# A change to a kernel

A Trainium2 kernel in raw Bass. Each change is traced through the code before it is run; then its result is given, and at the end why.

## The inputs

From the reference program:

~~~python
kernel_name = 'mk_xattn_ffn_d2_seqx_r4_2d2a1c'
~~~

The reference program's inputs, by name, type and shape:

~~~text
x: float32 [8, 256, 256]
ctx_1024: float32 [8, 256, 256]
L0_xattn_igate_w: float32 [8, 768]
L0_xattn_igate_b: float32 [8]
L0_xattn_fgate_w: float32 [8, 768]
L0_xattn_fgate_b: float32 [8]
L0_xattn_norm_w: float32 [256]
L0_ffn_Wg: float32 [256, 32]
L0_ffn_W1: float32 [32, 256, 128]
L0_ffn_W2: float32 [32, 128, 256]
L0_ffn_W3: float32 [32, 256, 128]
L0_ffn_Ws1: float32 [256, 256]
L0_ffn_Ws2: float32 [256, 256]
L0_ffn_Ws3: float32 [256, 256]
L1_xattn_pe: float32 [512, 64]
L1_xattn_W_in: float32 [256, 256]
L1_xattn_b_in: float32 [256]
L1_xattn_g_ln: float32 [256]
L1_xattn_beta_ln: float32 [256]
L1_xattn_Wp1: float32 [64, 320]
L1_xattn_bp1: float32 [320]
L1_xattn_Wp2: float32 [320, 256]
L1_xattn_bp2: float32 [256]
L1_xattn_a: float32 [1]
L1_xattn_g1: float32 [256]
L1_xattn_be1: float32 [256]
L1_xattn_W1a: float32 [256, 512]
L1_xattn_b1a: float32 [512]
L1_xattn_W1b: float32 [512, 256]
L1_xattn_b1b: float32 [256]
L1_xattn_g2: float32 [256]
L1_xattn_be2: float32 [256]
L1_xattn_W2a: float32 [256, 512]
L1_xattn_b2a: float32 [512]
L1_xattn_W2b: float32 [512, 256]
L1_xattn_b2b: float32 [256]
L1_ffn_w_router: float32 [256, 8]
L1_ffn_w_gating: float32 [256, 8]
L1_ffn_w_gate: float32 [8, 256, 1024]
L1_ffn_w_up: float32 [8, 256, 1024]
L1_ffn_w_down: float32 [8, 1024, 256]
~~~

## The kernel

This version passes the check below. Parts that the changes do not touch are left out, as marked.

~~~python
import concourse.bass as bass
from concourse import mybir
from contextlib import ExitStack
F32 = mybir.dt.float32
F32R = mybir.dt.float32r
BF16 = mybir.dt.bfloat16
U32 = mybir.dt.uint32
I32 = mybir.dt.int32
ALU = mybir.AluOpType
ACT = mybir.ActivationFunctionType
AXX = mybir.AxisListType.X
P = 128
B, SEQ, D = 8, 256, 256
NT = B * SEQ // P
NH, DH = 8, 32
E0, TOPK = 32, 4
# ... lines 17 to 19 left out
BLK = 512
UW = 3 * BLK
EPS = 1e-5
ARENA = 212800 // 64 * 64
U_FA, U_FB, U_L1 = 1, 3, 5
N_L1 = 32
TILES = B * SEQ * TOPK // P + E0
PAIRS = TILES // 2
EW = 3 * D
RING = 6
# ... lines 30 to 38 left out
def build(nc, dram, out_d):
    ctx = ExitStack()
    with ctx:
# ... lines 42 to 45 left out
        def at(name, shape, dt=F32, off=None):
            n = 2 if dt == BF16 else 4
            for s in shape[1:]:
                n *= s
            n = (n + 63) // 64 * 64
            if off is None:
                off = top[0]
                top[0] += n
            start[name], end[name] = off, off + n
            return nc.alloc_sbuf_tensor_at(name, shape, dt, offset=off)
        x = at("x", [P, NT, D])
        dcw = at("dcw", [P, NT, D])
        ya = at("ya", [P, NT, D])
        xn = at("xn", [P, NT, D])
        xTH = at("xTH", [P, 2, NT * P], F32R)
        xTL = at("xTL", [P, 2, NT * P], F32R)
        wS = at("wS", [P, 2, UW])
        wH = at("wH", [P, 2, UW], F32R)
        wL = at("wL", [P, 2, UW], F32R)
# ... lines 65 to 90 left out
        tilen = at("tilen", [P, TILES])
        rt = at("rt", [P, 4, E0])
# ... lines 93 to 98 left out
        etf = at("etf", [1, 2, TILES])
        words = at("words", [1, PAIRS + 4], I32)
        ptab = at("ptab", [1, E0], I32)
# ... lines 102 to 105 left out
        wg0L = at("wg0L", [P, 2, E0], F32R)
# ... lines 107 to 124 left out
        eS = at("eS", [P, 3, EW])
# ... lines 126 to 128 left out
        kT = at("kT", [P, 2, NT * P], F32, start["xTL"])
        qM = at("qM", [P, 12, SEQ], F32, start["wS"])
        gateW = at("gateW", [P, 4, B, P], F32, start["wH"])
# ... lines 132 to 142 left out
        MHL = at("MHL", [P, 256], F32R, end["ones"])
        id2 = at("id2", [P, 64], F32, end["MHL"])
        hC = at("hC", [P, B, 512], F32, start["xn"])
# ... lines 146 to 151 stand in the diff
        bT = at("bT", [P, 2, D], F32R, start["bcv"])
        oT = at("oT", [P, P], F32R, start["tri"])
        bf = at("bf", [P, 2, D], F32R, start["sc1"])
# ... lines 155 to 159 left out
        scA = at("scA", [P, NT], F32, end["u8"])
        ofA = at("ofA", [P, NT], F32, end["scA"])
        scN = at("scN", [P, 3, NT], F32, end["ofA"])
        ofN = at("ofN", [P, 3, NT], F32, end["scN"])
        assert end["fH"] <= end["eS"] and end["fL0"] <= end["xn"] and end["ofN"] <= end["sc2"] and end["oT"] <= end["tri"]
        eHL = at("eHL", [P, RING, 2, EW], F32R, start["wS"])
        assert end["eHL"] <= end["wL"]
        eFlat = eHL[:, :, :, :].rearrange("p r a c -> p (r a c)")
        xl = at("xl", [P, 4, 2, D], F32, start["ya"])
# ... lines 169 to 173 left out
        cmpt = at("cmpt", [1, TILES, E0], F32, start["dcw"])
        upf = at("upf", [1, PAIRS + 4], F32, end["cmpt"])
        downf = at("downf", [1, PAIRS + 4], F32, end["upf"])
        downw = at("downw", [1, PAIRS + 4], I32, end["downf"])
        lgT = at("lgT", [E0, NT * P], F32, start["vext"])
        yg = at("yg", [P, 4, TOPK, D], F32, start["vext"])
        assert end["yg"] <= end["vext"]
        zn = at("zn", [P, B, 2, D], F32, start["ya"])
        Zs = at("Zs", [P, 2, 4, 512], F32, start["wS"])
        FZ = at("FZ", [P, 4, FT], F32, end["Zs"])
        sS = at("sS", [P, UW], F32, start["wH"] + 4 * UW)
# ... lines 185 to 201 left out
        assert end["FZ"] <= start["sS"] and end["sL"] <= end["wL"] and end["WG"] <= end["hH"]
# ... lines 203 to 205 left out
        def sem(name):
            return ctx.enter_context(nc.semaphore(name))
        x_loaded = sem("x_loaded")
# ... lines 209 to 214 stand in the diff
        out_stored = sem("out_stored")
        var_done = sem("var_done")
        std_done = sem("std_done")
# ... lines 218 to 265 left out
        xT_copied = sem("xT_copied")
        xT_high = sem("xT_high")
        xT_low = sem("xT_low")
# ... lines 269 to 275 left out
        counts_done = sem("counts_done")
        cw_done = sem("cw_done")
        bias_ready = sem("bias_ready")
# ... lines 279 to 284 stand in the diff
        counts_read = sem("counts_read")
        slots_done = sem("slots_done")
        table_done = sem("table_done")
# ... lines 288 to 305 left out
        tile_done = sem("tile_done")
        gathered = [sem(f"gathered{i}") for i in range(4)]
        combined = sem("combined")
        w_high = sem("w_high")
        w_low = sem("w_low")
        up_done = sem("up_done")
# ... lines 312 to 329 left out
        def f32(ap):
            return ap.bitcast(F32)
        def blocks(t, slot, plain):
            v = t[:, slot, :].rearrange("p (a c) -> p a c", c=BLK)
            return v[:, 0:3:2, :] if plain else v
        @block.sync
        def _(sp):
            xv = dram["x"].rearrange("b (h p) d -> p (b h) d", p=P)
            cv = dram["ctx"].rearrange("b (h p) d -> p (b h) d", p=P)
            sp.dma_start(ident[:, :], dram["ident"]).then_inc(const_loaded, 16)
            sp.dma_start(x[:, :, :], xv).then_inc(x_loaded, 16)
            sp.dma_start(cx[:, :, :], cv).then_inc(ctx_loaded, 16)
            for t, n in ((gwt, "gw"), (gbias, "gbias"), (maskT, "maskT"), (bcv, "bcv"), (cols, "cols"), (iot, "iot"), (tilen, "tilen"),
                         (tri, "tri"), (wg0, "wg0"), (wg1, "wg1"), (alog, "alog"), (nl, "nl")):
                sp.dma_start(t[tuple(slice(None) for _ in t.shape)], dram[n]).then_inc(const_loaded, 16)
            def load(u, slot, src, plain=False):
                wait(sp, w_low, u - 1)
                sp.dma_start(blocks(wS, slot, plain), src.rearrange("p (a c) -> p a c", c=BLK)).then_inc(stage_loaded[slot], 16)
            sp.wait_ge(zero_done, 1)
            zv = xs_d.rearrange("(a p c) d -> a p (c d)", p=P, c=UW // D)
            for a in range(TILES * D // UW):
                sp.dma_start(zv[a], qM[:, 6:12, :].rearrange("p i c -> p (i c)")).then_inc(zeros_stored, 16)
            sp.wait_ge(gates_done, 1)
            sp.wait_ge(vext_done, 1)
            for t, n in ((FZ, "fz"), (FW, "fw"), (Win, "win"), (peT, "pet"), (Wp1, "wp1"), (Wp2, "wp2")):
                sp.dma_start(t[tuple(slice(None) for _ in t.shape)], dram[n]).then_inc(conv_loaded, 16)
            sp.wait_ge(pv_done, B * NH)
            sp.dma_start(GI[:, :, :], dram["gi"]).then_inc(inverse_loaded, 16)
            sp.wait_ge(zlin_done, B)
# ... lines 359 to 370 stand in the diff
            ov = out_d.rearrange("b (h p) d -> p (b h) d", p=P)
            for g in range(4):
                sp.wait_ge(evac_done, 4 * (M_L1 + 4 * N_L1) - 16 + 4 * (g + 1))
                sp.dma_start(ov[:, 4 * g:4 * g + 4, :], x[:, 4 * g:4 * g + 4, :]).then_inc(out_stored, 16)
            sp.wait_ge(out_stored, 64)
        @block.vector
        def _(dve):
            steps = [0]
            def link(ins):
                steps[0] += 1
                ins.then_inc(dve_step, 1)
                dve.wait_ge(dve_step, steps[0])
            lns = [0]
            def layernorm(src, dst, counted=False, between=None):
# ... lines 385 to 399 left out
                for n in range(NT):
                    dve.tensor_scalar(dst[:, n, :], src[:, n, :], mv[:, n, 0:1], rs[:, n:n + 1],
                                      ALU.subtract, ALU.mult).then_inc(norm_done, 1)
# ... lines 403 to 441 left out
            dve.tensor_copy(sel[:, :, :], id2[:, :].unsqueeze(2).to_broadcast([P, 64, P])).then_inc(sel_done, 1)
# ... lines 443 to 514 left out
            def split_gates():
# ... lines 516 to 518 left out
                dve.tensor_tensor(wg1L[:, :, :], wg1[:, :, :], f32(wg1H[:, :, :]), ALU.subtract).then_inc(gate_split, 1)
# ... lines 520 to 556 left out
            dve.tensor_tensor(sc0[:, :, :], lg, bc(m1, E0), ALU.subtract).then_inc(shifted_done, 1)
# ... lines 558 to 568 left out
            io = iot[:, :].unsqueeze(1).to_broadcast([P, NT, E0])
            link(dve.tensor_tensor(sc1[:, :, :], io, bc(ixf[:, :, 0], E0), ALU.is_equal))
            for k in range(1, TOPK):
                link(dve.tensor_tensor(sc2[:, :, :], io, bc(ixf[:, :, k], E0), ALU.is_equal))
# ... lines 573 to 579 left out
            link(dve.tensor_tensor(rt[:, 0, :], sc2[:, NT - 1, :], tot[:, NT - 1, :], ALU.add))
            dve.tensor_tensor(sc2[:, :, :], ps[:, 6, :].rearrange("p (n e) -> p n e", n=NT), sc2[:, :, :], ALU.add).then_inc(counts_read, 1)
            dve.wait_ge(counts_read, 1)
            link(dve.tensor_scalar(rt[:, 0, :], rt[:, 0, :], float(CAP), None, ALU.min))
            link(dve.tensor_scalar(cmp8[:, 0, :], tilen[:, 0:8], float(P), None, ALU.mult))
            link(dve.tensor_copy(cmp8[:, 1:E0, :], cmp8[:, 0:1, :].to_broadcast([P, E0 - 1, 8])))
            link(dve.tensor_tensor(cmp8[:, :, :], rt[:, 0, :].unsqueeze(2).to_broadcast([P, E0, 8]), cmp8[:, :, :], ALU.is_gt))
            link(dve.tensor_reduce(rt[:, 1, :], cmp8[:, :, :], AXX, ALU.add))
            link(dve.memset(rt[:, 0, :], 1.0))
            link(dve.tensor_tensor_scan(rt[:, 2, :], rt[:, 0, :], rt[:, 1, :], 0.0, ALU.mult, ALU.add))
            link(dve.tensor_tensor(rt[:, 3, :], rt[:, 2, :], rt[:, 1, :], ALU.subtract))
            link(dve.tensor_scalar(rt[:, 3, :], rt[:, 3, :], float(P), None, ALU.mult))
            link(dve.tensor_scalar(sc3[:, :, :], sc2[:, :, :], float(CAP), FAR, ALU.is_ge, ALU.mult))
            link(dve.tensor_tensor(sc2[:, :, :], sc2[:, :, :], sc3[:, :, :], ALU.add))
            link(dve.tensor_tensor(sc2[:, :, :], sc2[:, :, :], rt[:, 3:4, :].to_broadcast([P, NT, E0]), ALU.add))
            for k in range(TOPK):
                link(dve.tensor_tensor(sc1[:, :, :], io, bc(ixf[:, :, k], E0), ALU.is_equal))
                link(dve.tensor_tensor(sc1[:, :, :], sc1[:, :, :], sc2[:, :, :], ALU.mult))
                link(dve.tensor_reduce(slk[:, :, k], sc1[:, :, :], AXX, ALU.add))
                dve.tensor_copy(idS[:, :, k], slk[:, :, k]).then_inc(slots_done, 1)
            link(dve.tensor_scalar(okk[:, :, :], slk[:, :, :], 0.5 * FAR, None, ALU.is_lt))
# ... lines 601 to 639 stand in the diff
                fh = n % 2
                z = Zs[0:FT, n % 2, :, :].rearrange("p a (b d) -> p a b d", b=2)
                m = tv[0:FT, :, :].rearrange("p a (b d) -> p a b d", b=2)
                def w(first, step):
                    return WG[0:FT, 2 * first + fh:8:2 * step, :].unsqueeze(2).to_broadcast([FT, 4 // step, 2, D])
# ... lines 645 to 647 left out
                link(dve.tensor_tensor(tv[0:FT, 0::2, :], tv[0:FT, 0::2, :], tv[0:FT, 1::2, :], ALU.subtract))
# ... lines 649 to 655 left out
            def tile_low(q, b):
                dve.wait_ge(tT_high, q + 1)
                wait(dve, tU_done, q - 1)
                dve.tensor_tensor(hL[:, b, :], ps[:, b, :], f32(hH[:, b, :]), ALU.subtract).then_inc(tT_low, 1)
# ... lines 660 to 664 left out
            def hidden_low(q, b):
                dve.wait_ge(tH_high, q + 1)
                wait(dve, tile_done, pairs_done(q - 1))
                dve.tensor_tensor(rhL[:, b, :, :], ps[:, 4 + b, 0:D].rearrange("p (t c) -> p t c", t=2), f32(rhH[:, b, :, :]),
                                  ALU.subtract).then_inc(tH_low, 1)
            def tile_out(q, b, ring, stored):
                dve.wait_ge(tile_done, pairs_done(q + 1))
# ... lines 672 to 697 left out
            def combine(n):
                dve.wait_ge(gathered[n % 4], 64 * (n // 4 + 1))
                for k in range(TOPK):
                    last = dve.scalar_tensor_tensor(x[:, n, :], yg[:, n % 4, k, :], wk[:, n, k:k + 1], x[:, n, :], ALU.mult, ALU.add)
                    if k < TOPK - 1:
                        link(last)
                last.then_inc(combined, 1)
# ... lines 705 to 712 left out
            def scales(kind, src, g):
# ... lines 714 to 720 left out
                if kind == "A":
# ... lines 722 to 725 left out
                    dve.tensor_copy(scA[:, r], y8[:, 0:4])
                    dve.tensor_tensor(scN[:, j, r], y8[:, 0:4], y8[:, 4:8], ALU.mult)
                    link(dve.scalar_tensor_tensor(ofA[:, r], mv[:, r, 0], -1.0, y8[:, 0:4], ALU.mult, ALU.mult))
                    dve.tensor_tensor(ofN[:, j, r], ofA[:, r], y8[:, 4:8], ALU.mult).then_inc(scaled[kind], 1)
# ... lines 730 to 734 left out
            def turned_low(kind, g):
                for c in range(2):
                    dve.wait_ge(xT_copied, 8 + 2 * turn(kind, g) + c + 1)
                    src = ps[:, 2 + c, :] if kind == "L" else tF[:, c, :]
                    dve.tensor_tensor(xTL[:, c, g * 512:(g + 1) * 512], src, f32(xTH[:, c, g * 512:(g + 1) * 512]),
                                      ALU.subtract).then_inc(xT_low, 1)
            def ffn_low(kind, g, c):
                n = FIRST + 4 * BLOCKS.index((kind, g)) + c
                dve.wait_ge(silu_done, n + 1)
                dve.tensor_tensor(hL[:, n % 2, :], hF[:, n % 2, :], f32(hH[:, n % 2, :]), ALU.subtract).then_inc(h_low, 1)
            def block_out(kind, g):
                pos = BLOCKS.index((kind, g))
# ... lines 747 to 753 stand in the diff
                    acc = ps[:, 4 + 2 * (pos % 2) + t // 2, (t % 2) * D:(t % 2 + 1) * D]
                    dve.tensor_tensor(dst[:, 4 * g + t, :], acc, dst[:, 4 * g + t, :], ALU.add).then_inc(evac_done, 1)
                dve.wait_ge(evac_done, 4 * (M_FA + pos + 1))
                if kind == "A":
                    t = ya[:, 4 * g:4 * g + 4, :]
                    dve.tensor_tensor(t, t, dcw[:, 4 * g:4 * g + 4, :], ALU.mult).then_inc(block_added, 1)
                    dve.wait_ge(block_added, g + 1)
                    scales("B", ya, g)
# ... lines 762 to 764 left out
            link(dve.tensor_tensor(bh[:, :, :], bcv[:, 0:2, :], f32(bf[:, :, :]), ALU.subtract))
            link(dve.tensor_scalar(bh[:, :, :], bh[:, :, :], ident[:, 1:2], None, ALU.mult))
            link(dve.scalar_tensor_tensor(bT[:, :, :], f32(bf[:, :, :]), ident[:, 0:1], bh[:, :, :], ALU.mult, ALU.add))
            dve.tensor_tensor(oT[:, :], ident[:, 0:1].to_broadcast([P, P]), ident[:, 1:2].to_broadcast([P, P]), ALU.add).then_inc(bias_ready, 1)
            dve.wait_ge(bias_ready, 1)
            for n in range(4):
                combine(n)
            dve.wait_ge(combined, 4)
            scales("A", x, 0)
# ... lines 774 to 791 stand in the diff
                if g >= 1:
# ... lines 793 to 806 stand in the diff
            turned_low("B", 3)
            turned_low("L", 2)
            for c in range(4):
                ffn_low("B", 3, c)
# ... lines 811 to 814 left out
            smb = sm[:, :, :].unsqueeze(3).to_broadcast([P, NT, 2, E1])
            dve.wait_ge(logits_done, 2)
            link(dve.tensor_reduce(sm[:, :, :], l1, AXX, ALU.max))
            link(dve.tensor_tensor(s1, l1, smb, ALU.subtract))
            dve.tensor_scalar(s1[:, :, 1, :], s1[:, :, 1, :], 10.0, None, ALU.mult).then_inc(shifted_done, 1)
            dve.wait_ge(exp_done, 2)
            link(dve.tensor_reduce(sm[:, :, :], s1, AXX, ALU.add))
# ... lines 822 to 824 left out
            link(dve.tensor_reduce(sm2[:, :], sc1[:, :, 0:8], AXX, ALU.add))
# ... lines 826 to 831 left out
            def expert_step(it, local):
                n, b = it * 16 + (8 * U_L1 + local), local % 2
# ... lines 834 to 839 left out
            def expert_low(it, local):
                n, b = it * 16 + (8 * U_L1 + local), local % 2
                dve.wait_ge(h_high, n + 1 - PLAIN)
                dve.tensor_tensor(hL[:, b, :], hF[:, b, :], f32(hH[:, b, :]), ALU.subtract).then_inc(h_low, 1)
            def mixed(it, pair, half):
                m = it * 8 + (M_L1 + pair)
                dve.wait_ge(down_done, it * 16 + (8 * U_L1 + 2 * pair + 2))
# ... lines 847 to 866 left out
        def _(act):
# ... lines 868 to 876 left out
            def mix_copy(j, dst):
                act.wait_ge(mixT_done, j + 1)
                act.activation(dst, ps[:, j % 4, :], ACT.Identity).then_inc(mixT_copied, 1)
# ... lines 880 to 886 left out
            act.activation(rg[:, :], ps[:, 4, 0:256], ACT.Identity, bias=gbias[:, :]).then_inc(gates_copied, 1)
# ... lines 888 to 890 left out
            act.activation(r3[64:, :], r2[64:, :], ACT.Ln, bias=1.0).then_inc(softplus_done, 1)
            act.wait_ge(logf_done, 1)
            act.activation(rF[0:64, :], rF[64:, :], ACT.Copy).then_inc(logf_moved, 1)
# ... lines 894 to 902 left out
            for i in range(B * NH):
# ... lines 904 to 906 left out
                act.activation(Dm[:, i % 2, 256:384], ps[:, 2 + i % 2, 256:384], ACT.Exp, bias=aT[:, 1, i:i + 1]).then_inc(decay_done, 1)
# ... lines 908 to 913 left out
            act.activation(rstd[:, :, :, :], rstd[:, :, :, :], ACT.Exp, scale=-0.5).then_inc(head_rstd, 1)
            act.activation(ea[:, :], alog[:, :], ACT.Exp).then_inc(window_done, 1)
            act.wait_ge(window_done, 1)
            act.activation(wnd[:, :], nl[:, :], ACT.Exp, scale=ea[:, :]).then_inc(window_done, 1)
# ... lines 918 to 923 left out
            act.activation(ea[:, :], alog[:, :], ACT.Copy).then_inc(window_done, 1)
            act.wait_ge(filtF_done, 1)
            act.activation(WF[0:FT, :, :].rearrange("p e d -> p (e d)"), ps[0:FT, 0:4, :].rearrange("p a c -> p (a c)"),
                           ACT.Copy).then_inc(filtF_copied, 1)
            for g in range(4):
                deviation_group(g)
            def transposed(r, gain=None, offset=None, groups=range(4)):
                for j in range(2 * groups[0], 2 * groups[-1] + 2):
# ... lines 932 to 937 left out
                    else:
                        last = act.activation(tF[:, c, :], ps[:, j % 4, :], ACT.Identity,
                                              scale=cols[:, gain + c:gain + c + 1], bias=cols[:, offset + c:offset + c + 1])
                    last.then_inc(xT_copied, 1)
            def copy_logits(q, width):
                for g in range(4):
                    act.wait_ge(logitsT_done, 4 * q + g + 1)
                    act.activation(lgT[0:width, g * 512:(g + 1) * 512], ps[0:width, 4 + g, :], ACT.Copy).then_inc(logitsT_copied, 1)
            def split_high(u, slot, loaded, plain=False):
                act.wait_ge(stage_loaded[slot], loaded)
                wait(act, down_done, (u - 1) * 8)
                act.activation(blocks(wH, slot, plain), blocks(wS, slot, plain), ACT.Copy).then_inc(w_high, 1)
            def silu(n, b, muls):
                wait(act, mul_done, n - 1 - muls)
                act.wait_ge(up_done, n + 1)
# ... lines 953 to 958 left out
            act.wait_ge(stage_loaded[0], 16)
            act.activation(sH[:, :], sS[:, :], ACT.Copy).then_inc(w_high, 1)
            for i in range(8):
                silu(i, i % 2, 0)
            def inverse_copy(q):
                for h in range(2):
                    act.wait_ge(inv_done, 2 * (q + 1))
                    act.activation(dcw[:, 4 * q + h:4 * q + 4:2, :], ps[:, 4 + 2 * (q % 2) + h, :].rearrange("p (b d) -> p b d", b=2),
                                   ACT.Copy).then_inc(inv_copied, 1)
            def spectrum_copy(n):
                act.wait_ge(zF_done, n + 1)
                wait(act, prod_dve, n - 1)
                act.activation(Zs[0:FT, n % 2, :, :], ps[0:FT, 0:4, :], ACT.Copy).then_inc(zF_copied, 1)
            act.wait_ge(table_done, 1)
# ... lines 973 to 976 left out
            act.activation(WG[0:FT, :, :], WF[0:FT, :, :], ACT.Copy).then_inc(filter_moved, 1)
# ... lines 978 to 994 left out
            def tile_high(q, b):
                act.wait_ge(tT_done, q + 1)
                wait(act, tU_done, q - 1)
                act.activation(hH[:, b, :], ps[:, b, :], ACT.Copy).then_inc(tT_high, 1)
# ... lines 999 to 1002 left out
            def hidden_high(q, b):
                act.wait_ge(tHT_done, q + 1)
                wait(act, tile_done, pairs_done(q - 1))
                act.activation(rhH[:, b, :, :], ps[:, 4 + b, 0:D].rearrange("p (t c) -> p t c", t=2), ACT.Copy).then_inc(tH_high, 1)
# ... lines 1007 to 1009 left out
            act.wait_ge(table_done, 1)
# ... lines 1011 to 1028 left out
            with act.Fori(1, PAIRS // 4 - 1) as it:
                body(it)
            body(PAIRS // 4 - 1, last=True)
            store_pair(PAIRS - 2, 2)
            store_pair(PAIRS - 1, 3)
            def normalise(kind, g):
                src, dst = {"A": (x, xnA), "B": (ya, xnB), "L": (x, xnL)}[kind]
                j = "ABL".index(kind)
                act.wait_ge(scaled[kind], g + 1)
                if g:
# ... lines 1039 to 1048 stand in the diff
                for c in range(2):
                    act.wait_ge(xT_done, 8 + 2 * i + c + 1)
                    high = xTH[:, c, g * 512:(g + 1) * 512]
                    if kind == "L":
                        act.activation(high, ps[:, 2 + c, :], ACT.Identity).then_inc(xT_copied, 1)
                    else:
                        gain, offset = (0, 2) if kind == "A" else (4, 6)
                        scale, bias = cols[:, gain + c:gain + c + 1], cols[:, offset + c:offset + c + 1]
                        act.wait_ge(xT_low, 8 + 2 * older[-1] + c + 1 if older else 8)
                        act.activation(tF[:, c, :], ps[:, 2 + c, :], ACT.Identity, scale=scale, bias=bias)
                        act.activation(high, ps[:, 2 + c, :], ACT.Identity, scale=scale, bias=bias).then_inc(xT_copied, 1)
            def ffn_silu(kind, g, c):
                n = FIRST + 4 * BLOCKS.index((kind, g)) + c
                col = (8 if kind == "A" else 12) + c
                act.wait_ge(up_done, n + 1)
                wait_low(act, n - 1)
# ... lines 1065 to 1078 stand in the diff
                if g >= 1:
                    turned("B", g - 1)
                ffn_silu("A", g, 2)
# ... lines 1082 to 1087 stand in the diff
                normalise("B", g)
                if g >= 1:
                    ffn_silu("B", g - 1, 2)
# ... lines 1091 to 1106 stand in the diff
            act.wait_ge(shifted_done, 2)
            s1 = sc0[:, :, 0:16]
            act.activation(s1, s1, ACT.Exp).then_inc(exp_done, 1)
            def experts(it, last):
# ... lines 1111 to 1119 stand in the diff
        @block.gpsimd
        def _(pool):
            steps = [0]
            def link(ins):
                steps[0] += 1
                ins.then_inc(pool_step, 1)
                pool.wait_ge(pool_step, steps[0])
# ... lines 1127 to 1147 left out
            pool.wait_ge(zeros_stored, 16 * (TILES * D // UW))
            def rows_of(ap):
                return ap.rearrange("p s h -> p (s h)").unsqueeze(2).to_broadcast([P, 2 * NH, DH])
            mask_queries(range(10))
            for b in range(B):
# ... lines 1153 to 1155 left out
                pool.tensor_tensor(hc, hN[:, b % 2, :].rearrange("p (g d) -> p g d", d=DH), rows_of(mean[:, b % 2, :, :]),
                                   ALU.subtract).then_inc(head_centred, 1)
# ... lines 1158 to 1165 left out
            def low_parts(r, groups=range(4)):
                for j in range(2 * groups[0], 2 * groups[-1] + 2):
                    g, c = j // 2, j % 2
                    pool.wait_ge(xT_high, 8 * r + j + 1)
                    pool.tensor_tensor(xTL[:, c, g * 512:(g + 1) * 512], tF[:, j % 2, :],
                                       f32(xTH[:, c, g * 512:(g + 1) * 512]), ALU.subtract).then_inc(xT_low, 1)
            def add_bias(r, which, g):
                pool.wait_ge(norm_done, NT * (r + 1) + 4 * g + 4)
                t = ya[:, 4 * g:4 * g + 4, :]
                pool.tensor_tensor(t, t, bcv[:, which:which + 1, :].to_broadcast([P, 4, D]), ALU.add).then_inc(bias_added, 1)
            def split_low(u, slot, plain=False):
                pool.wait_ge(w_high, u + 1)
                pool.tensor_tensor(blocks(wL, slot, plain), blocks(wS, slot, plain), f32(blocks(wH, slot, plain)),
                                   ALU.subtract).then_inc(w_low, 1)
            def low(n, b):
                pool.wait_ge(h_high, n + 1)
                pool.tensor_tensor(hL[:, b, :], hF[:, b, :], f32(hH[:, b, :]), ALU.subtract).then_inc(h_low, 1)
            def split_expert(e):
                high, low_ = eHL[:, SLOT[e % RING], 0, :], eHL[:, SLOT[e % RING], 1, :]
                if e >= RING:
                    pool.wait_ge(tile_done, pool.value_load(ptab[0:1, e - RING:e - RING + 1], min_val=1, max_val=TILES + 1))
                pool.wait_ge(estage_loaded[e % 3], e // 3 * 16 + 16)
                pool.tensor_tensor(high, eS[:, e % 3, :], zcol[:, :].to_broadcast([P, EW]), ALU.add).then_inc(ew_high, 1)
                pool.wait_ge(ew_high, e + 1)
                pool.tensor_tensor(low_, eS[:, e % 3, :], f32(high), ALU.subtract).then_inc(ew_ready, 1)
            low_parts(0)
            pool.wait_ge(w_high, 1)
            pool.tensor_tensor(sL[:, :], sS[:, :], f32(sH[:, :]), ALU.subtract).then_inc(w_low, 1)
            pool.wait_ge(zeros_stored, 16 * (TILES * D // UW))
            def scatter(count):
                for _ in range(count):
# ... lines 1197 to 1199 left out
                    pool.indirect_dma_start(xs_d, bass.IndirectOffsetOnAxis(ap=idS[:, n, k:k + 1], axis=0), xn[:, n, :], None,
                                            bounds_check=TILES * P - 1, oob_is_err=False).then_inc(scattered, 16)
# ... lines 1202 to 1204 left out
            pool.wait_ge(table_done, 1)
            pool.wait_ge(evac_done, 4 * M_FA)
            for e in range(E0):
                if e == 3:
# ... lines 1209 to 1214 stand in the diff
            def gather(n):
                wait(pool, combined, n - 3)
                for k in range(TOPK):
                    pool.indirect_dma_start(yg[:, n % 4, k, :], None, ys_d, bass.IndirectOffsetOnAxis(ap=idG[:, n, k:k + 1], axis=0),
                                            bounds_check=TILES * P - 1, oob_is_err=False).then_inc(gathered[n % 4], 16)
            def add_residual(g):
                pool.wait_ge(block_added, g + 1)
                t = x[:, 4 * g:4 * g + 4, :]
                pool.tensor_tensor(t, t, ya[:, 4 * g:4 * g + 4, :], ALU.add).then_inc(residual_added, 1)
            def second_low(i):
                pool.wait_ge(w_high, 4 + i)
# ... lines 1226 to 1233 stand in the diff
                second_low(i)
            for g in range(4):
                if g:
# ... lines 1237 to 1241 left out
            split_low(U_L1, 1)
            def experts(it, last):
                split_low(it * 2 + (U_L1 + 1), 0)
                if not last:
                    split_low(it * 2 + (U_L1 + 2), 1)
# ... lines 1247 to 1250 left out
        def _(pe):
# ... lines 1252 to 1362 left out
            def up(n, local, u, slot, muls):
                g, c, b = local % 8 // 2, local % 2, local % 2
                if local % 8 == 0:
                    pe.wait_ge(w_low, u + 1)
# ... lines 1367 to 1377 left out
                last.then_inc(up_done, 1)
# ... lines 1379 to 1465 left out
            def tile_down(q, b, v):
# ... lines 1467 to 1469 left out
                for t in range(2):
# ... lines 1471 to 1474 left out
                    last.then_inc(tile_done, 1)
# ... lines 1476 to 1480 left out
            pe.sem_inc(tile_done, 1)
# ... lines 1482 to 1499 left out
            def turn(kind, g):
                i = TURNS.index((kind, g))
                src = {"A": xnA, "B": xnB, "L": xnL}[kind]
                pe.wait_ge(normed[kind], 4 * g + 4)
# ... lines 1504 to 1510 left out
            def ffn_up(kind, g, c):
                n = FIRST + 4 * BLOCKS.index((kind, g)) + c
                if c == 0:
                    pe.wait_ge(xT_low, 8 + 2 * TURNS.index((kind, g)) + 2)
                    pe.wait_ge(w_low, 3 if kind == "A" else 5)
# ... lines 1516 to 1526 left out
                last.then_inc(up_done, 1)
# ... lines 1528 to 1547 left out
            pe.wait_ge(tM_done, PAIRS)
            pe.wait_ge(tH_low, PAIRS)
            pe.wait_ge(tY_done, PAIRS)
# ... lines 1551 to 1607 left out
def constants(np):
# ... lines 1609 to 1627 left out
    return {"ident": np.eye(P).astype(f), "fz": forward(p).astype(f), "fw": fw.astype(f), "gi": gfull.astype(f),
            "maskT": mask, "tri": tri, "nl": nl.astype(f), "iot": np.tile(np.arange(E0), (P, 1)).astype(f),
            "tilen": np.tile(np.arange(TILES), (P, 1)).astype(f)}
def kernel(**inputs):
# ... lines 1632 to 1636 left out
    I = {k: np.asarray(v) for k, v in inputs.items()}
# ... lines 1638 to 1641 left out
    A = constants(np)
# ... lines 1643 to 1674 left out
    A = {k: np.ascontiguousarray(v) for k, v in A.items()}
    dram = {k: nc.dram_tensor("in_" + k, v.shape, mybir.dt.from_np(v.dtype), kind="ExternalInput").ap() for k, v in A.items()}
# ... lines 1677 to 1680 left out
~~~

## The check

Each version is built for the chip and then run in the instruction-level simulator with its race detector on. The run must end, and the outputs must be finite and agree with the reference within bounds. A version can fail by a data race, a semaphore race, a deadlock, NaN or inf, wrong values, a read of memory that it has not written, or a refusal by the build. The simulator fills memory that was never written with NaN and refuses most reads of bytes that still belong to an earlier tile.

## Change 1, to the kernel above

~~~diff
--- before.py
+++ after.py
@@ -146,6 +146,7 @@
         xnA = at("xnA", [P, 4, D], F32, start["xn"])
         xnB = at("xnB", [P, 4, D], F32, end["xnA"])
         xnL = at("xnL", [P, 4, D], F32, end["xnB"])
+        rawA = at("rawA", [P, 2, 2, BLK], F32, start["xTL"])
         fH = at("fH", [P, 2, 2, BLK], F32R, start["eS"])
         fL0 = at("fL0", [P, 2, BLK], F32R, end["xnL"])
         fL1 = at("fL1", [P, 2, BLK], F32R, start["sg"])
@@ -209,6 +210,7 @@
         ctx_loaded = sem("ctx_loaded")
         const_loaded = sem("const_loaded")
         conv_loaded = sem("conv_loaded")
+        first_loaded = sem("first_loaded")
         inverse_loaded = sem("inverse_loaded")
         filter_moved = sem("filter_moved")
         stage_loaded = [sem("stage0_loaded"), sem("stage1_loaded")]
@@ -279,6 +281,7 @@
         scaled = {k: sem("scaled" + k) for k in "ABL"}
         normed = {k: sem("normed" + k) for k in "ABL"}
         block_added = sem("block_added")
+        rows_made = sem("rows_made")
         residual_added = sem("residual_added")
         xs_d = nc.dram_tensor("slots_in", (TILES * P, D), F32, kind="Internal").ap()
         ys_d = nc.dram_tensor("slots_out", (TILES * P, D), F32, kind="Internal").ap()
@@ -359,12 +362,15 @@
             sp.dma_start(sS[:, :], dram["w0"][0]).then_inc(stage_loaded[0], 16)
             sp.wait_ge(zeros_stored, 16 * (TILES * D // UW))
             sp.wait_ge(filter_moved, 1)
+            sp.wait_ge(up_done, 8)
+            for i in range(2):
+                sp.dma_start(rawA[:, i, :, :], dram["wab"][i].rearrange("p (a c) -> p a c", c=BLK)).then_inc(first_loaded, 16)
             for e in range(E0):
                 wait(sp, ew_ready, e - 2)
                 sp.dma_start(eS[:, e % 3, :], dram["wr"][e]).then_inc(estage_loaded[e % 3], 16)
             sp.wait_ge(tile_done, TILES + 1)
-            for i in range(4):
-                load(U_FA + i, (U_FA + i) % 2, dram["wab"][i], plain=True)
+            for i in range(2):
+                sp.dma_start(blocks(wS, 1 - i, True), dram["wab"][2 + i].rearrange("p (a c) -> p a c", c=BLK)).then_inc(stage_loaded[1 - i], 16)
             with sp.Fori(0, N_L1 // 2) as it:
                 load(it * 2 + U_L1, 1, dram["w1"][bass.ds(it * 2, 1)].rearrange("a p c -> (a p) c"))
                 load(it * 2 + U_L1 + 1, 0, dram["w1"][bass.ds(it * 2 + 1, 1)].rearrange("a p c -> (a p) c"))
@@ -601,39 +607,47 @@
             dve.tensor_tensor(wk[:, :, :], mx8[:, :, 0:TOPK], okk[:, :, :], ALU.mult)
             link(dve.tensor_tensor(slk[:, :, :], slk[:, :, :], okk[:, :, :], ALU.mult))
             dve.tensor_copy(idG[:, :, :], slk[:, :, :]).then_inc(slots_done, 1)
-            link(dve.tensor_tensor(cmpt[:, :, :], rt[0:1, 2:3, :].to_broadcast([1, TILES, E0]),
-                                   tilen[0:1, :].unsqueeze(2).to_broadcast([1, TILES, E0]), ALU.is_le))
-            link(dve.tensor_reduce(etf[:, 0, :], cmpt[:, :, :], AXX, ALU.add))
-            link(dve.tensor_scalar(etf[:, 0, :], etf[:, 0, :], float(E0 - 1), None, ALU.min))
-            sixths = cmpt[:, :, 0:5]
-            link(dve.tensor_scalar(rt[0:1, 0, 0:5], tilen[0:1, 0:5], float(RING), float(RING), ALU.mult, ALU.add))
-            link(dve.tensor_tensor(sixths, etf[:, 0, :].unsqueeze(2).to_broadcast([1, TILES, 5]),
-                                   rt[0:1, 0:1, 0:5].to_broadcast([1, TILES, 5]), ALU.is_ge))
-            link(dve.tensor_reduce(etf[:, 1, :], sixths, AXX, ALU.add))
-            link(dve.scalar_tensor_tensor(etf[:, 1, :], etf[:, 1, :], -float(RING), etf[:, 0, :], ALU.mult, ALU.add))
-            back = cmpt[:, :, 5]
-            link(dve.tensor_scalar(back, etf[:, 1, :], 3.0, -6.0, ALU.is_ge, ALU.mult))
-            link(dve.tensor_tensor(etf[:, 1, :], etf[:, 1, :], back, ALU.add))
-            link(dve.tensor_scalar(etf[:, 1, :], etf[:, 1, :], 3.0, float(2 * EW // 256), ALU.add, ALU.mult))
-            link(dve.scalar_tensor_tensor(etf[:, 1, 0:PAIRS], etf[:, 1, 1::2], 32.0, etf[:, 1, 0::2], ALU.mult, ALU.add))
-            link(dve.memset(upf[:, :], 0.0))
-            link(dve.memset(downf[:, :], 0.0))
-            link(dve.tensor_scalar(upf[:, 3:3 + PAIRS], etf[:, 0, 1::2], 1.0, None, ALU.add))
-            link(dve.scalar_tensor_tensor(upf[:, 3:3 + PAIRS], etf[:, 1, 0:PAIRS], 256.0, upf[:, 3:3 + PAIRS], ALU.mult, ALU.add))
-            link(dve.tensor_copy(downf[:, 5:4 + PAIRS], etf[:, 1, 0:PAIRS - 1]))
-            link(dve.tensor_copy(downf[:, 0:1], etf[:, 1, PAIRS - 1:PAIRS]))
-            link(dve.tensor_copy(words[:, :], upf[:, :]))
-            link(dve.tensor_copy(downw[:, :], downf[:, :]))
-            link(dve.tensor_scalar(downw[:, :], downw[:, :], 18, None, ALU.logical_shift_left))
-            link(dve.tensor_scalar(rt[0:1, 3, :], rt[0:1, 2, :], 1.0, None, ALU.add))
-            dve.tensor_copy(ptab[:, :], rt[0:1, 3, :])
-            dve.tensor_tensor(words[:, :], words[:, :], downw[:, :], ALU.bitwise_or).then_inc(table_done, 1)
+            def table(part):
+                if part == 0:
+                    link(dve.tensor_tensor(cmpt[:, :, :], rt[0:1, 2:3, :].to_broadcast([1, TILES, E0]),
+                                           tilen[0:1, :].unsqueeze(2).to_broadcast([1, TILES, E0]), ALU.is_le))
+                if part == 1:
+                    link(dve.tensor_reduce(etf[:, 0, :], cmpt[:, :, :], AXX, ALU.add))
+                if part == 2:
+                    link(dve.tensor_scalar(etf[:, 0, :], etf[:, 0, :], float(E0 - 1), None, ALU.min))
+                    sixths = cmpt[:, :, 0:5]
+                    link(dve.tensor_scalar(rt[0:1, 0, 0:5], tilen[0:1, 0:5], float(RING), float(RING), ALU.mult, ALU.add))
+                    link(dve.tensor_tensor(sixths, etf[:, 0, :].unsqueeze(2).to_broadcast([1, TILES, 5]),
+                                           rt[0:1, 0:1, 0:5].to_broadcast([1, TILES, 5]), ALU.is_ge))
+                    link(dve.tensor_reduce(etf[:, 1, :], sixths, AXX, ALU.add))
+                    link(dve.scalar_tensor_tensor(etf[:, 1, :], etf[:, 1, :], -float(RING), etf[:, 0, :], ALU.mult, ALU.add))
+                if part == 3:
+                    back = cmpt[:, :, 5]
+                    link(dve.tensor_scalar(back, etf[:, 1, :], 3.0, -6.0, ALU.is_ge, ALU.mult))
+                    link(dve.tensor_tensor(etf[:, 1, :], etf[:, 1, :], back, ALU.add))
+                    link(dve.tensor_scalar(etf[:, 1, :], etf[:, 1, :], 3.0, float(2 * EW // 256), ALU.add, ALU.mult))
+                    link(dve.scalar_tensor_tensor(etf[:, 1, 0:PAIRS], etf[:, 1, 1::2], 32.0, etf[:, 1, 0::2], ALU.mult, ALU.add))
+                    link(dve.memset(upf[:, :], 0.0))
+                if part == 4:
+                    link(dve.memset(downf[:, :], 0.0))
+                    link(dve.tensor_scalar(upf[:, 3:3 + PAIRS], etf[:, 0, 1::2], 1.0, None, ALU.add))
+                    link(dve.scalar_tensor_tensor(upf[:, 3:3 + PAIRS], etf[:, 1, 0:PAIRS], 256.0, upf[:, 3:3 + PAIRS], ALU.mult, ALU.add))
+                    link(dve.tensor_copy(downf[:, 5:4 + PAIRS], etf[:, 1, 0:PAIRS - 1]))
+                    link(dve.tensor_copy(downf[:, 0:1], etf[:, 1, PAIRS - 1:PAIRS]))
+                    link(dve.tensor_copy(words[:, :], upf[:, :]))
+                    link(dve.tensor_copy(downw[:, :], downf[:, :]))
+                if part == 5:
+                    link(dve.tensor_scalar(downw[:, :], downw[:, :], 18, None, ALU.logical_shift_left))
+                    link(dve.tensor_scalar(rt[0:1, 3, :], rt[0:1, 2, :], 1.0, None, ALU.add))
+                    dve.tensor_copy(ptab[:, :], rt[0:1, 3, :])
+                    dve.tensor_tensor(words[:, :], words[:, :], downw[:, :], ALU.bitwise_or).then_inc(table_done, 1)
             for i in range(8):
                 step(i, i % 2, 0)
                 dve.wait_ge(h_high, i + 1)
                 dve.tensor_tensor(hL[:, i % 2, :], hF[:, i % 2, :], f32(hH[:, i % 2, :]), ALU.subtract).then_inc(shared_low, 1)
                 if i in (2, 4, 6):
                     evacuate(i // 2 - 1, i - 1, i // 2 - 1, (i // 2 - 1) % 2, x, None)
+                table(i)
             evacuate(3, 7, 3, 1, x, None)
             dve.wait_ge(filter_moved, 1)
             for n in range(8):
@@ -747,7 +761,7 @@
                 dst = ya if kind == "A" else x
                 dve.wait_ge(down_done, FIRST + 4 * pos + 4)
                 if kind == "A":
-                    dve.wait_ge(normed["A"], 4 * g + 4)
+                    dve.wait_ge(rows_made, 4 * g + 4)
                 else:
                     dve.wait_ge(residual_added, g + 1)
                 for t in range(4):
@@ -774,18 +788,20 @@
             turned_low("A", 0)
             for g in range(4):
                 later = [4 * g + 4 + t for t in range(4)] if g < 3 else []
-                if later:
-                    combine(later[0])
+                for n in later[0:2]:
+                    combine(n)
                 ffn_low("A", g, 0)
                 ffn_low("A", g, 1)
                 if g >= 1:
                     turned_low("B", g - 1)
-                if later:
-                    combine(later[1])
+                for n in later[2:3]:
+                    combine(n)
                 ffn_low("A", g, 2)
                 if g >= 2:
                     turned_low("L", g - 2)
                 ffn_low("A", g, 3)
+                for n in later[3:4]:
+                    combine(n)
                 if g >= 1:
                     ffn_low("B", g - 1, 0)
                 block_out("A", g)
@@ -793,14 +809,10 @@
                     ffn_low("B", g - 1, 1)
                     ffn_low("B", g - 1, 2)
                 if later:
-                    combine(later[2])
-                if g >= 1:
-                    ffn_low("B", g - 1, 3)
-                if later:
-                    combine(later[3])
                     dve.wait_ge(combined, 4 * g + 8)
                     scales("A", x, g + 1)
                 if g >= 1:
+                    ffn_low("B", g - 1, 3)
                     block_out("B", g - 1)
                 if later:
                     turned_low("A", g + 1)
@@ -1039,10 +1051,11 @@
                     act.wait_ge(xT_done, 8 + 2 * TURNS.index((kind, g - 1)) + 2)
                 for t in range(4):
                     n = 4 * g + t
-                    if kind == "A":
-                        act.activation(ya[:, n, :], x[:, n, :], ACT.Identity, scale=scA[:, n:n + 1], bias=ofA[:, n:n + 1])
                     act.activation(dst[:, t, :], src[:, n, :], ACT.Identity, scale=scN[:, j, n:n + 1],
                                    bias=ofN[:, j, n:n + 1]).then_inc(normed[kind], 1)
+            def residual_rows(g):
+                for n in range(4 * g, 4 * g + 4):
+                    act.activation(ya[:, n, :], x[:, n, :], ACT.Identity, scale=scA[:, n:n + 1], bias=ofA[:, n:n + 1]).then_inc(rows_made, 1)
             def turned(kind, g):
                 i = TURNS.index((kind, g))
                 older = [q for q in range(i) if TURNS[q][0] != "L"]
@@ -1065,14 +1078,13 @@
                 act.activation(hF[:, n % 2, :], ps[:, n % 2, :], ACT.Silu, bias=cols[:, col:col + 1])
                 act.wait_ge(down_done, n - 1)
                 act.activation(hH[:, n % 2, :], ps[:, n % 2, :], ACT.Silu, bias=cols[:, col:col + 1]).then_inc(silu_done, 1)
+            act.wait_ge(first_loaded, 32)
+            act.wait_ge(tile_done, TILES + 1)
             for i in range(2):
-                act.wait_ge(stage_loaded[1 - i], 16 + 16 * i)
-                act.activation(blocks(wH, 1 - i, True), blocks(wS, 1 - i, True), ACT.Copy).then_inc(w_high, 1)
-            for i in range(2):
-                act.wait_ge(stage_loaded[1 - i], 32 + 16 * i)
-                act.activation(fH[:, i, :, :], blocks(wS, 1 - i, True), ACT.Copy).then_inc(w_high, 1)
+                act.activation(blocks(wH, 1 - i, True), rawA[:, i, :, :], ACT.Copy).then_inc(w_high, 1)
             normalise("A", 0)
             turned("A", 0)
+            residual_rows(0)
             for g in range(4):
                 ffn_silu("A", g, 0)
                 ffn_silu("A", g, 1)
@@ -1082,6 +1094,10 @@
                 if g >= 2:
                     turned("L", g - 2)
                 ffn_silu("A", g, 3)
+                if g == 0:
+                    for i in range(2):
+                        act.wait_ge(stage_loaded[1 - i], 16 + 16 * i)
+                        act.activation(fH[:, i, :, :], blocks(wS, 1 - i, True), ACT.Copy).then_inc(w_high, 1)
                 if g >= 1:
                     ffn_silu("B", g - 1, 0)
                     ffn_silu("B", g - 1, 1)
@@ -1091,16 +1107,16 @@
                     ffn_silu("B", g - 1, 3)
                 if g < 3:
                     normalise("A", g + 1)
+                    turned("A", g + 1)
+                    residual_rows(g + 1)
                 if g >= 1:
                     normalise("L", g - 1)
-                if g < 3:
-                    turned("A", g + 1)
             turned("B", 3)
             turned("L", 2)
             for c in range(4):
                 ffn_silu("B", 3, c)
                 if c == 1:
-                    split_high(U_L1, 1, 16 * (U_L1 // 2 + 1))
+                    split_high(U_L1, 1, 16 * (U_L1 // 2))
             normalise("L", 3)
             turned("L", 3)
             copy_logits(1, 16)
@@ -1111,9 +1127,9 @@
                 for local in range(16):
                     silu(it * 16 + (8 * U_L1 + local), local % 2, PLAIN)
                     if local == 2:
-                        split_high(it * 2 + (U_L1 + 1), 0, it * 16 + 16 * (U_L1 // 2 + 2))
+                        split_high(it * 2 + (U_L1 + 1), 0, it * 16 + 16 * (U_L1 // 2 + 1))
                     if local == 10 and not last:
-                        split_high(it * 2 + (U_L1 + 2), 1, it * 16 + 16 * (U_L1 // 2 + 2))
+                        split_high(it * 2 + (U_L1 + 2), 1, it * 16 + 16 * (U_L1 // 2 + 1))
             with act.Fori(0, N_L1 // 2 - 1) as it:
                 experts(it, False)
             experts(N_L1 // 2 - 1, True)
@@ -1209,6 +1225,9 @@
                     pool.wait_ge(prod_dve, 8)
                     pool.wait_ge(zF_done, 8)
                 split_expert(e)
+            for i in range(2):
+                pool.wait_ge(w_high, 2 + i)
+                pool.tensor_tensor(blocks(wL, 1 - i, True), rawA[:, i, :, :], f32(blocks(wH, 1 - i, True)), ALU.subtract).then_inc(w_low, 1)
             pool.wait_ge(slots_done, TOPK + 1)
             for i in range(4):
                 pool.wait_ge(tile_stored[i], PAIRS // 4 * 16)
@@ -1226,8 +1245,6 @@
                 pool.tensor_tensor((fL0, fL1)[i][:, :, :], blocks(wS, 1 - i, True), f32(fH[:, i, :, :]), ALU.subtract).then_inc(w_low, 1)
             for n in range(4):
                 gather(n)
-            split_low(1, 1, True)
-            split_low(2, 0, True)
             for n in range(4, 8):
                 gather(n)
             for i in range(2):
~~~

### Trace

1. The diff, in order.
- `rawA` [P,2,2,512] F32 is placed at `start["xTL"]`.
- Semaphores `first_loaded` and `rows_made` are added.
- SP loads `wab[0..1]` into `rawA` after `up_done` 8, and only `wab[2..3]` into `wS` after `tile_done`.
- DVE splits the table code into `table(0..5)` inside the loop over eight steps.
- `block_out("A")` waits on `rows_made`.
- DVE reorders `combine`, `scales("A")` and `ffn_low("B",g-1,3)`.
- ACT moves the `ya` rows into `residual_rows`, reads `rawA` for `wH`, delays `fH` into g = 0, puts `turned("A",g+1)` before `normalise("L",g-1)`, and lowers the `split_high` counts.
- Pool makes `wL` from `rawA` after the expert loop and drops `split_low(1)` and `split_low(2)`.

2. Sizes. `rawA` is 2·2·512·4 = 8192 bytes. `xTL` is 2·2048·4 = 16384 bytes, so `rawA` is exactly `xTL[:,0,:]`. No space is added. Each load has shape [P,2,512] on both sides, which matches `blocks(...,True)`, that is `v[:, 0:3:2, :]`.

3. Does the `rawA` load overtake readers of `xTL`? SP waits `up_done` 8, which follows the eight shared up groups. PE queue order completes matmuls in order, as the Trainium skill's TensorE page states. `low_parts(0)` feeds those groups. Aliases in lines 132–142, 169–173 and 185–201 are left out, so another buffer at `xTL` during the convolution or the tile loop cannot be excluded or asserted.

4. Stage counts. `stage_loaded[0]` is 16 after `sS`. `wab[2]` gives slot 1 = 16 and `wab[3]` gives slot 0 = 32. `fH` waits `16 + 16 * i` on slot `1 - i`: 16, then 32, which matches. For u = 5, slot 1 reaches 32 = `16 * (5 // 2)`. For u = 6, slot 0 reaches 48 = 16·3. For u = 7, slot 1 reaches 48. Each later trip adds 16 to both sides. `first_loaded` 32 is the full sum of two DMAs, so no partial count can pass for a finished load.

5. `w_high` and `w_low`. ACT raises `w_high` for the shared weights (1), `wab[0..1]` (2, 3) and `fH` (4, 5). Pool waits `2 + i`, and later `second_low` waits `4 + i`. `w_low` goes 1, 2, 3, 4, 5. `load(5)` needs `w_low` 4, after slot 1 was read by `second_low(0)`. `load(6)` needs 5. The counts hold. The `wS` loads no longer wait on `w_low`, but the first conversions no longer read `wS`, and `tile_done` TILES+1 covers `eHL`.

6. Table parts. `cmpt` is 96·32·4 = 12288 bytes inside the 16384 of `dcw`. `sixths` lives only in part 2 and `back` only in part 3. Parts 0 to 5 run at i = 0..5, while i = 6 and 7 call with no match. Could a wait for `table_done` block the steps? ACT issues all eight `silu` before `act.wait_ge(table_done, 1)`, and SP and Pool waits come after work the steps need. The `evacuate` calls write `x`. No cycle appears.

7. `residual_rows(g)` raises `rows_made` four times, so `4 * g + 4` is right. Is `x` changed before ACT reads it? Pool's `add_residual(g)` waits `block_added`, raised in `block_out("A", g)` after the `rows_made` wait. Rows combined early belong to group g+1. This closes.

8. Deadlock around g = 0. DVE needs gathers 4..7, and Pool issues them before `second_low`; gather 7 needs `combined` 4, reached before the loop. ACT reaches `fH` after `ffn_silu("A", 0, 3)`, whose up needs `w_low` 3, already given. Pool then gets `w_high` 4. At g = 1 `combine(8)` needs gathers that follow `second_low`. At g ≥ 1 DVE's `scales("A", x, g + 1)` now precedes `ffn_low("B", g - 1, 3)` and waits only for gathers. `turned("A",g+1)` keeps its place among the turns, and its `xT_low` wait is met by `turned_low("B", g - 1)`. PE's printed lines show no wait that closes a cycle.

9. Are the readers of `rawA` finished before `xTL` is written again? The next writer is `turned_low("A", 0)`, writing `xTL[:, 0, 0:512]`, the first 2048 bytes, which is half of `rawA[:,0]`. Later groups write the rest: g = 2 and 3 land on `rawA[:,1]`. DVE waits only `xT_copied` ≥ 9 there.

10. ACT reader: the copy of `rawA` precedes `normalise("A", 0)`, then `normed`, PE turn, `xT_done`, then ACT's own `xT_copied`. ACT is strict FIFO and its later completion carries the earlier copy. This closes.

11. Pool reader: `pool.tensor_tensor(blocks(wL, 1 - i, True), rawA[:, i, :, :], ...).then_inc(w_low, 1)`. Who waits for `w_low` 2 before DVE writes? ACT's `turned("A", 0)` waits `xT_low` 8, old counts. PE's `turn` waits `normed`; lines 1504–1510 are left out. `ffn_up("A",0,0)` waits `xT_low` 10 first and then `w_low` 3, so that wait comes after the DVE write.

12. Could the gathers carry the order? Pool issues `gather(0..3)` after the subtraction, DVE waits `gathered`, combines, and then reaches `turned_low`. Between the subtraction and the gathers Pool waits `w_high`, `slots_done` and `tile_stored`, none of them its own completion. The Trainium skill's GPSIMD page says consecutive Pool instructions are not a barrier between Q7 cores, and descriptor generation is done by a pair of cores. A gather's completion is therefore not shown to prove that all eight cores finished reading `rawA`. The passing code put the corresponding split on `wS`, whose reload was guarded by `w_low`; this read has no such guard.

13. In time the margin is wide: a gather, four combines, scales, normalisation and transposes stand between, so the bytes would normally be right. A detector that credits Pool program order across the gather would accept it.

14. Weighing. Counts, shapes, table and wait chains close. The riskiest access is Pool's read of `rawA` against DVE's `xTL` write, ordered only by Pool issue order through a DMA. No printed semaphore line closes it, so the forecast is a data race, with a real possibility that issue order is accepted and the version passes.

Verdict before the run: it fails with a data race (chance of passing: 45 in 100).

### Result

The version failed with a data race.

~~~text
RaceCondition: Single-core race (core 0)
WRITE(xTL_54) without proper synchronization with prior op READ(rawA_141) which is Pool instruction #261, but this WRITE is only synchronized with Pool instructions through #260.
Prior Instruction I-5331 :  PL TensorTensor wait:S[w_high]>=2 out=[dt.float32r@wL_57_set+1536:[[3072, 128], [1024, 2], [1, 512]]] in=[dt.float32@rawA_141_set:[[2048, 128], [1, 1024]], dt.float32@wH_56_set+1536:[[3072, 128], [1024, 2], [1, 512]]] op=AluOpType.subtract  update:S[w_low]++1
Current Instruction I-1826 : DVE TensorTensor wait:S[xT_copied]>=9 out=[dt.float32r@xTL_54_set:[[4096, 128], [1, 512]]] in=[dt.float32@tF_62_set:[[1024, 128], [1, 512]], dt.float32@xTH_53_set:[[4096, 128], [1, 512]]] op=AluOpType.subtract  update:S[xT_low]++1
~~~

## Trying a fix

Steps 11 and 12 found this: Pool's #261, reading `rawA_141` and raising `w_low` to 2, is unordered before DVE's `xTL_54` write, which waits only `xT_copied` 9. DVE must wait for `w_low` 3, which also covers the second read of `rawA`, before the first overwrite.

~~~diff
--- before.py
+++ after.py
@@ -786,4 +786,5 @@
             dve.wait_ge(combined, 4)
             scales("A", x, 0)
+            dve.wait_ge(w_low, 3)
             turned_low("A", 0)
             for g in range(4):
~~~

Both Pool subtractions raise `w_low` to 2 and 3 on completion, so every later DVE write to `xTL` follows them. They precede gathers that DVE already awaits, so no cycle is added. Counts 4 and 5 come only after `fH`, which needs the up groups fed by `turned_low("A", 0)`, hence after the new wait. The remaining risk is a later fault that this stop hid, likely in left-out lines around the reordered combines or turns. Chance of passing: 83 in 100.

The patched version passed the check.

The pass confirms that the missing wait was the fault and that no second one lay behind it in the simulator; the patched version was not run on a chip. The patch cures it and keeps the whole change. For the second read it waits earlier than it must: the first overwrite touches `rawA[:, 0]` alone, so it could have run beside the second subtraction. A Pool wait for `w_low` 3 before `gather(0)` is another place, untried.

## Why change 1 failed

A compute instruction's read is ordered before another engine's later write by a chain of waits that starts from its own completion, or from that of a later compute instruction on the same in-order engine, as step 10 uses for ACT. To the race detector, a DMA issued behind it on the same queue supplies none unless the queue waited for that completion, or drained, before issuing the DMA. The run bears this out for the race detector.

Before the change these two splits read `wS`, and its reload was held by `wait(sp, w_low, u - 1)`. Moving their source onto `xTL` left that protection with the old buffer.

For a chip, the GPSIMD page says consecutive Pool instructions are not a barrier between cores; that does not settle whether the order is missing there. Whether the late write ever overtakes the read was not run.

The trace in hindsight. The forecast was right, and steps 11 and 12 decided it. The sizes, the stage counts 16, 32, 48 and `xT_copied` 9 recount correctly. The first result settles the doubt of step 13: issue order through the gather is not credited. The patched version's pass also settles, for the simulator, the open doubts of steps 3 and 8 about left-out aliases and PE lines. Step 11 left PE's `turn` partly open because of left-out lines; the message shows that nothing there ordered the read.

To carry over. When a staging buffer is laid over a live tensor, look on the path from each compute instruction's read to the next writer on another engine for a wait that counts that read's completion, or a later compute completion or explicit drain of the same engine; the completion of a DMA issued behind such a read supplies it only where the queue waited for the read, or drained, before issuing the DMA.
